# Paired tile loads for the two expert passes: scratch row layout, slot-to-row index arithmetic and load semaphores

A Trainium2 kernel in raw Bass, reviewed for correctness before it was run.

## The reference

~~~python
import numpy as np
import jax
import jax.numpy as jnp
def _softmax(x, axis=-1):
    return jax.nn.softmax(x, axis=axis)
def _gelu(x):
    return jax.nn.gelu(x, approximate=True)
def _silu(x):
    return jax.nn.silu(x)
def _sigmoid(x):
    return jax.nn.sigmoid(x)
def _layernorm(x, axis=-1, eps=1e-05):
    m = jnp.mean(x, axis=axis, keepdims=True)
    v = jnp.var(x, axis=axis, keepdims=True)
    return (x - m) / jnp.sqrt(v + eps)
def _scatter_add(tgt, idx, src, axis=0):
    return tgt.at[idx].add(src)
def _segment_sum(src, seg, n):
    return jax.ops.segment_sum(src, seg, n)
kernel_name = 'mk_prb_d1_jaxref_r8_142960'
def setup_inputs(seed: int=0):
    np.random.seed(seed)
    _w = jnp.asarray
    def _L0_attn_setup():
        import jax, jax.numpy as jnp
        import numpy as np
        D_MODEL = 128
        LN_EPS = 1e-05
        DEN_EPS = 1e-06
        def _layer_norm(x, g, b):
            mu = jnp.mean(x, axis=-1, keepdims=True)
            var = jnp.mean(jnp.square(x - mu), axis=-1, keepdims=True)
            return (x - mu) * jax.lax.rsqrt(var + LN_EPS) * g + b
        key = jax.random.key(seed)
        ks = jax.random.split(key, 7)
        s = 1.0 / np.sqrt(D_MODEL)
        x = jax.random.normal(ks[0], (4, 256, D_MODEL), dtype=jnp.float32)
        qkv_w = jax.random.uniform(ks[1], (D_MODEL, 3 * D_MODEL), jnp.float32, -s, s)
        qkv_b = jax.random.uniform(ks[2], (3 * D_MODEL,), jnp.float32, -s, s)
        gate_w = jax.random.uniform(ks[3], (D_MODEL, D_MODEL), jnp.float32, -s, s)
        gate_b = jax.random.uniform(ks[4], (D_MODEL,), jnp.float32, -s, s)
        ln_g = jnp.ones((D_MODEL,), jnp.float32)
        ln_b = jnp.zeros((D_MODEL,), jnp.float32)
        return {'x': x, 'qkv_w': qkv_w, 'qkv_b': qkv_b, 'gate_w': gate_w, 'gate_b': gate_b, 'ln_g': ln_g, 'ln_b': ln_b}
    _L0_attn_in = _L0_attn_setup()
    def _L0_ffn_setup():
        import jax, jax.numpy as jnp
        import numpy as np
        B, T, D, E, FF, K = (4, 128, 128, 8, 256, 2)
        SINKHORN_ITERS = 3
        def _sinkhorn(log_alpha, iters=SINKHORN_ITERS):
            for _ in range(iters):
                log_alpha = log_alpha - jax.nn.logsumexp(log_alpha, axis=-1, keepdims=True)
                log_alpha = log_alpha - jax.nn.logsumexp(log_alpha, axis=-2, keepdims=True)
            gates = jnp.exp(log_alpha)
            return gates / (jnp.sum(gates, axis=-1, keepdims=True) + 1e-08)
        key = jax.random.key(seed)
        ks = jax.random.split(key, 7)
        scale = 0.02
        return {'x': jax.random.normal(ks[0], (B, T, D), dtype=jnp.float32), 'router_w': jax.random.normal(ks[1], (E, D), dtype=jnp.float32) * scale, 'router_b': jnp.zeros((E,), dtype=jnp.float32), 'temperature': jnp.ones((1,), dtype=jnp.float32) * 0.5, 'wg': jax.random.normal(ks[2], (E, D, FF), dtype=jnp.float32) * scale, 'wp': jax.random.normal(ks[3], (E, D, FF), dtype=jnp.float32) * scale, 'wo': jax.random.normal(ks[4], (E, FF, D), dtype=jnp.float32) * scale}
    _L0_ffn_in = _L0_ffn_setup()
    _d = {'L0_attn_x': _L0_attn_in['x'], 'L0_attn_qkv_w': _L0_attn_in['qkv_w'], 'L0_attn_qkv_b': _L0_attn_in['qkv_b'], 'L0_attn_gate_w': _L0_attn_in['gate_w'], 'L0_attn_gate_b': _L0_attn_in['gate_b'], 'L0_attn_ln_g': _L0_attn_in['ln_g'], 'L0_attn_ln_b': _L0_attn_in['ln_b'], 'L0_ffn_router_w': _L0_ffn_in['router_w'], 'L0_ffn_router_b': _L0_ffn_in['router_b'], 'L0_ffn_temperature': _L0_ffn_in['temperature'], 'L0_ffn_wg': _L0_ffn_in['wg'], 'L0_ffn_wp': _L0_ffn_in['wp'], 'L0_ffn_wo': _L0_ffn_in['wo']}
    _x0 = _d['L0_attn_x']
    _d['L0_attn_x'] = jax.random.normal(jax.random.fold_in(jax.random.key(seed), 1), (8, 1024, 128), dtype=_x0.dtype)
    del _x0
    return _d
def reference(L0_attn_x, L0_attn_qkv_w, L0_attn_qkv_b, L0_attn_gate_w, L0_attn_gate_b, L0_attn_ln_g, L0_attn_ln_b, L0_ffn_router_w, L0_ffn_router_b, L0_ffn_temperature, L0_ffn_wg, L0_ffn_wp, L0_ffn_wo):
    def _L0_attn_ref(x, qkv_w, qkv_b, gate_w, gate_b, ln_g, ln_b):
        import jax, jax.numpy as jnp
        import numpy as np
        D_MODEL = 128
        LN_EPS = 1e-05
        DEN_EPS = 1e-06
        def _layer_norm(x, g, b):
            mu = jnp.mean(x, axis=-1, keepdims=True)
            var = jnp.mean(jnp.square(x - mu), axis=-1, keepdims=True)
            return (x - mu) * jax.lax.rsqrt(var + LN_EPS) * g + b
        B, T, D = x.shape
        xn = _layer_norm(x, ln_g, ln_b)
        qkv = xn @ qkv_w + qkv_b
        q, k, v = jnp.split(qkv, 3, axis=-1)
        gate = jax.nn.sigmoid(xn @ gate_w + gate_b)
        k = k * gate
        q = jax.nn.elu(q) + 1.0
        k = jax.nn.elu(k) + 1.0
        attn = jnp.einsum('btd,bsd->bts', q, k)
        mask = jnp.tril(jnp.ones((T, T), dtype=attn.dtype))
        attn = attn * mask
        out_num = jnp.einsum('bts,bsd->btd', attn, v)
        k_cumsum = jnp.cumsum(k, axis=1)
        out_den = jnp.sum(q * k_cumsum, axis=-1, keepdims=True) + DEN_EPS
        return out_num / out_den
    def _L0_ffn_ref(x, router_w, router_b, temperature, wg, wp, wo):
        import jax, jax.numpy as jnp
        import numpy as np
        B, T, D, E, FF, K = (4, 128, 128, 8, 256, 2)
        SINKHORN_ITERS = 3
        def _sinkhorn(log_alpha, iters=SINKHORN_ITERS):
            for _ in range(iters):
                log_alpha = log_alpha - jax.nn.logsumexp(log_alpha, axis=-1, keepdims=True)
                log_alpha = log_alpha - jax.nn.logsumexp(log_alpha, axis=-2, keepdims=True)
            gates = jnp.exp(log_alpha)
            return gates / (jnp.sum(gates, axis=-1, keepdims=True) + 1e-08)
        temp = jnp.maximum(temperature, 0.1)
        scores = (jnp.einsum('btd,ed->bte', x, router_w) + router_b) / temp
        gates = _sinkhorn(scores)
        topk_vals, topk_idx = jax.lax.top_k(gates, K)
        topk_gates = topk_vals / (jnp.sum(topk_vals, axis=-1, keepdims=True) + 1e-08)
        g = jax.nn.relu(jnp.einsum('btd,edf->btef', x, wg))
        p = jnp.einsum('btd,edf->btef', x, wp)
        all_out = jnp.einsum('btef,efd->bted', g * p, wo)
        gathered = jnp.take_along_axis(all_out, topk_idx[..., None], axis=2)
        expert_out = jnp.sum(gathered * topk_gates[..., None], axis=2)
        return x + expert_out
    x = L0_attn_x
    xn = _layernorm(x, axis=-1)
    x = x + _L0_attn_ref(xn, L0_attn_qkv_w, L0_attn_qkv_b, L0_attn_gate_w, L0_attn_gate_b, L0_attn_ln_g, L0_attn_ln_b) + _L0_ffn_ref(xn, L0_ffn_router_w, L0_ffn_router_b, L0_ffn_temperature, L0_ffn_wg, L0_ffn_wp, L0_ffn_wo)
    return x
_drawn_inputs = setup_inputs
def setup_inputs(seed=0):
    import zlib
    import numpy as np
    out = dict(_drawn_inputs(seed))
    spreads = {'L0_attn_ln_g': (1.0, 0.6), 'L0_attn_ln_b': (0.0, 0.691), 'L0_ffn_router_b': (0.0, 0.8)}
    factors = {'L0_attn_gate_w': 64.0,
     'L0_attn_gate_b': 64.0,
     'L0_ffn_router_w': 8.0,
     'L0_ffn_wg': 8.0,
     'L0_ffn_wp': 8.0,
     'L0_ffn_wo': 8.0,
     'L0_attn_qkv_w': 3.398,
     'L0_attn_qkv_b': 5.718}
    for name, (base, spread) in spreads.items():
        noise = np.random.default_rng([zlib.crc32(name.encode()), seed]).standard_normal(out[name].shape)
        drawn = base * np.exp(spread * noise) if base else spread * noise
        out[name] = jnp.asarray(drawn.astype(out[name].dtype))
    for name, factor in factors.items():
        out[name] = (out[name] * factor).astype(out[name].dtype)
    return out
~~~

## The kernel before

This version passed the check below.

Parts that the change does not touch are left out, as marked.

~~~python
from contextlib import ExitStack
import concourse.bass as bass
from concourse import mybir
F32 = mybir.dt.float32
F32R = mybir.dt.float32r
BF16 = mybir.dt.bfloat16
I32 = mybir.dt.int32
U32 = mybir.dt.uint32
ALU = mybir.AluOpType
ACT = mybir.ActivationFunctionType
AX_X = mybir.AxisListType.X
LN_EPS = 1e-5
DEN_EPS = 1e-6
GATE_EPS = 1e-8
SINKHORN_ITERS = 3
TEMP_MIN = 0.1
BIG = 4.0
def sparse_block_kernel(nc, x, qkv_w, qkv_b, gate_w, gate_b, ln_g, ln_b,
                        router_w, router_b, temperature, wg, wp, wo, out):
    P = nc.NUM_PARTITIONS
    B, T, D = x.shape
    E, _, FF = wg.shape
    C = T // P
    NT = B * C
    G = 4
    GW = G * P
    NG = NT // G
    GB = C // G
    D1 = D + 1
    FB = FF // P
    NTOK = NT * P
    K = E - 1
    K2 = 2 * K
    NE = NT + K - 1
    NB = 20
    AHEAD = 3
    PACK = 8
    NPACK = -(-NE // PACK)
    BASE, Z = slice(0, D), slice(D, 2 * D)
    GATE_UP, TOKEN, GATE_LOW, SLOT_UP = range(2 * D, 2 * D + 4)
    ROW_UP, ROW = 2 * D + 2, 2 * D + 4
    NOWHERE = 2 * NE * P
    assert D == P and C == 8 and GB == 2 and FB == 2 and NE % 2 == 0 and NB % 2 == 0 and K * NT <= 512
    x_view = x.rearrange("b (c p) d -> b p c d", p=P)
    out_rows = out.rearrange("b t d -> (b t) d")
    by_lower = nc.dram_tensor("by_lower", (NE * P, ROW), F32).ap()
    by_upper = nc.dram_tensor("by_upper", (NE * P, ROW_UP), F32).ap()
    with ExitStack() as ctx:
        def sb(name, shape, dt=F32):
            return ctx.enter_context(nc.sbuf_tensor(name, shape, dt))
        def sem(name):
            return ctx.enter_context(nc.semaphore(name))
        def steps(names):
            return [sem(name) for name in names.split()]
        rows = sb("rows", [P, NT, ROW])
        zT = sb("zT", [P, NT, P])
        ident = sb("ident", [P, P])
        ones = sb("ones", [P, P])
        causal = sb("causal", [P, P])
        minus = sb("minus", [P, P])
        blank = sb("blank", [P, ROW])
        w_raw = sb("w_raw", [P, 4 * D])
        w_in = sb("w_in", [P, 4 * D])
        w_sum = sb("w_sum", [P, 4 * D])
        bias_row = sb("bias_row", [P, 4 * D])
# ... lines 66 to 79 left out
        with nc.sbuf_tensor("w_gp", [P, E, 2 * FF], F32) as w_gp:
# ... lines 81 to 98 left out
        rA = sb("rA", [P, NT, E])
        rB = sb("rB", [P, NT, E])
        rC = sb("rC", [P, NT, E])
        rank = sb("rank", [P, E])
# ... lines 103 to 108 left out
            score[:].rearrange("p t e -> p (t e)")[:, a * NT:(a + 1) * NT] for a in range(6))
        class_no = sb("class_no", [P, K])
        tile_no = sb("tile_no", [1, NE])
        before_class = sb("before_class", [K2, K2])
        ones_h = sb("ones_h", [P, P], BF16)
        tile_h = sb("tile_h", [K2, P], BF16)
        before_h = sb("before_h", [P, P], BF16)
        cls = sb("cls", [P, 2, NT])
        member = sb("member", [P, 2, K, NT], BF16)
        tile_before = sb("tile_before", [NT, 2, K, NT], BF16)
        placed = sb("placed", [P, 2, K, NT])
        tile_sum = sb("tile_sum", [NT, K2], BF16)
        class_sum = sb("class_sum", [K2, 1], I32)
        class_tiles = sb("class_tiles", [K2, 1], I32)
        class_tilesf = sb("class_tilesf", [K2, 1])
        class_before = sb("class_before", [K2, K2], BF16)
        slot = sb("slot", [P, 2, NT])
        slot_u = sb("slot_u", [P, NT], U32)
        first_tile = sb("first_tile", [1, 2, K])
        next_first = sb("next_first", [1, K])
        class_len = sb("class_len", [1, K - 1])
        begun = placed[0:1].rearrange("o a k t -> o (a k t)")[:, 0:2 * NE * (K - 1)]\
            .rearrange("o (a n k) -> o a n k", a=2, k=K - 1)
        spare = rA[0:1].rearrange("o t e -> o (t e)")
        entry_cls = spare[:, 0:2 * NPACK * PACK].rearrange("o (a n) -> o a n", a=2)
        shifted = spare[:, 2 * NPACK * PACK:4 * NPACK * PACK].rearrange("o (r k) -> o r k", k=PACK)
        powers = sb("powers", [1, PACK])
        packed = sb("packed", [1, 2 * NPACK])
        packed_no = sb("packed_no", [1, 2 * NPACK], I32)
        need = sb("need", [1, NE])
        need_no = sb("need_no", [1, NE], I32)
        with ExitStack() as early:
            def first(name, shape, dt=F32):
                return early.enter_context(nc.sbuf_tensor(name, shape, dt))
            th = first("th", [P, GW])
            kg = first("kg", [P, GW])
            ek = first("ek", [P, GW])
# ... lines 146 to 154 left out
            rden = first("rden", [P, G])
        row = sb("row", [P, NB, ROW])
        xT_high = sb("xT_high", [P, 2, 2, P], F32R)
        xT_low = sb("xT_low", [P, 2, 2, P], F32R)
        relu = sb("relu", [P, 2, FF])
        h = sb("h", [P, 2, FF])
        hT = sb("hT", [P, 2, FB, P])
        psum = ctx.enter_context(nc.psum_tensor("psum", [P, 8, 512], F32))
        x_in = [sem(f"x_in{b}") for b in range(B)]
        (w_loaded, ew_loaded, const_ready, lower_cleared, upper_cleared, scattered) = steps(
            "w_loaded ew_loaded const_ready lower_cleared upper_cleared scattered")
        (rw_loaded, rw_pe, rw_step, w_scaled, w_summed, w_sum_saved, w_step) = steps(
            "rw_loaded rw_pe rw_step w_scaled w_summed w_sum_saved w_step")
        (stat_step, var_ready, sqrt_out, scale_ready, z_act, z_dve, zT_act, zT_dve, logit_ready, base_done) = steps(
            "stat_step var_ready sqrt_out scale_ready z_act z_dve zT_act zT_dve logit_ready base_done")
        zT_ready = [sem(f"zT_ready{g}") for g in range(NG)]
        (route_dve, route_act, route_pe) = steps("route_dve route_act route_pe")
        (g_ready, k_ready, q_ready, v_ready, th_done, kg_done, ek_done, eq_done, kp_done, qp_done, v_saved) = steps(
            "g_ready k_ready q_ready v_ready th_done kg_done ek_done eq_done kp_done qp_done v_saved")
        (a_ready, a_masked, kt_ready, kt_saved, s_ready, s_saved, o_ready, den_step, row_done) = steps(
            "a_ready a_masked kt_ready kt_saved s_ready s_saved o_ready den_step row_done")
        (w_rounded, w_split, class_counted, len_used, pack_ready) = steps(
            "w_rounded w_split class_counted len_used pack_ready")
        row_in = [sem(f"row_in{q}") for q in range(NB)]
        row_out = [sem(f"row_out{q}") for q in range(NB)]
        (row_turned, xT_rounded, xT_ready, gu_ready, relu_done, h_done, hT_ready, hT_saved, wo_done,
         y_saved, landed) = steps(
            "row_turned xT_rounded xT_ready gu_ready relu_done h_done hT_ready hT_saved wo_done y_saved landed")
        WQ, WK, WV, WG = (slice(i * D, (i + 1) * D) for i in range(4))
        NCONST = 9 + 5 + 6 + 1
        BLOCKS = [(0, 2 * C), (2 * C, 6 * C), (6 * C, NT)]
        DVE_GROUPS = 11
        ROOT_AFTER = 5
        TURN_ORDER = [0, 1, 2, 3, 4, 5, 6, 11, 7, 12, 8, 13, 9, 14, 10, 15]
        DENSE_AHEAD = {4: 4, 5: 1, 6: 1, 9: 1, 12: 1}
        turn_bank = {g: 4 + at % 3 for at, g in enumerate(TURN_ORDER)}
        EARLY = 3
        TABLES_AFTER = 6
        SHIFTED, TOKEN_MAX, DIAG, COL_SHIFTED = 4, 5, 9, 10
        ROUND = 6
        def col_summed(s):
            return COL_SHIFTED + ROUND * s + 2
        MEMBER_STEP = col_summed(SINKHORN_ITERS - 1) + 2 + 16
        TILE_SUM_STEP = MEMBER_STEP + 1
        CLASS_STEP = TILE_SUM_STEP + 4
        PLACED_STEP = CLASS_STEP + 15
        SLOTS_STEP = PLACED_STEP + 3
        TABLES_STEP = SLOTS_STEP + 12
        ROUTE_BANK = 2
        COUNT = slice(K * NT, K * NT + K2)
        FIRST = slice(K * NT + K2, K * NT + 2 * K2)
        PLACES = [(0, ROUTE_BANK), (1, 4)]
        def bank_q(n):
            return 1 if n <= EARLY else 2
        PE_COL_MAX, PE_COL_SPREAD, PE_COL_SUM = 1, 2, 3
        PE_COUNTS = PE_COL_SUM + SINKHORN_ITERS
        PE_CLASSES = PE_COUNTS + 1
        PE_SLOTS = PE_CLASSES + 1
        def states_before(n):
            return (C - 1) * (n // GB) + G * (n % GB)
        def turn_of(n):
            return n // NB + 1
        def load_numbers(engine, ap, top):
            _, numbers = nc.values_load_multi_w_load_instructions(
                ap, engines=[engine], min_val=0, max_val=top, bass_reorder=False,
                skip_runtime_bounds_check_because="eight class numbers below 8 in base 8")
            return numbers
        block = ctx.enter_context(nc.Block())
        @block.sync
        def _(sp):
            for b in range(B):
                sp.dma_start(rows[:, b * C:(b + 1) * C, BASE], x_view[b]).then_inc(x_in[b], 16)
            sp.dma_start(w_gp[:, :, 0:FF], wg.rearrange("e d f -> d e f")).then_inc(ew_loaded, 16)
            sp.dma_start(w_gp[:, :, FF:2 * FF], wp.rearrange("e d f -> d e f")).then_inc(ew_loaded, 16)
            sp.dma_start(w_o[:, :, :, :], wo.rearrange("e (b p) d -> p e b d", p=P)).then_inc(ew_loaded, 16)
            sp.wait_ge(const_ready, NCONST)
            sp.dma_start(by_lower.rearrange("(n p) r -> p n r", p=P),
                         blank[:].unsqueeze(1).to_broadcast([P, NE, ROW])).then_inc(lower_cleared, 16)
            sp.dma_start(by_upper.rearrange("(n p) r -> p n r", p=P),
                         blank[:, 0:ROW_UP].unsqueeze(1).to_broadcast([P, NE, ROW_UP])).then_inc(upper_cleared, 16)
            def load_row(n, source, target):
                q = n % NB
                if n >= NB:
                    sp.wait_ge(row_out[q], 16 * turn_of(n - NB))
                sp.dma_start(target, source).then_inc(row_in[q], 16)
            sp.wait_ge(scattered, 16 * NT)
            for i in range(NE):
                load_row(i, by_lower.rearrange("(t p) r -> t p r", p=P)[i], row[:, i % NB, :])
            sp.wait_ge(route_dve, TABLES_STEP)
            for i in range(NE):
                if i % 2 == 0:
                    sp.wait_ge(landed, sp.value_load(need_no[:, i + 1:i + 2], min_val=1, max_val=NE))
                load_row(NE + i, by_upper.rearrange("(t p) r -> t p r", p=P)[i], row[:, (NE + i) % NB, 0:ROW_UP])
        @block.gpsimd
        def _(pool):
            pool.memset(ones[:], 1.0).then_inc(const_ready, 1)
            pool.memset(ident[:], 0.0).then_inc(const_ready, 1)
            pool.memset(minus[:], -1.0 / P).then_inc(const_ready, 1)
            pool.memset(minus_one[:], -1.0).then_inc(const_ready, 1)
            pool.memset(causal[:], 1.0).then_inc(const_ready, 1)
            pool.memset(ones_h[:], 1.0).then_inc(const_ready, 1)
            pool.memset(tile_h[:], float(P)).then_inc(const_ready, 1)
            pool.memset(before_h[:], 1.0).then_inc(const_ready, 1)
            pool.memset(before_class[:], 1.0).then_inc(const_ready, 1)
            def count_up(target, pattern, base, per_partition=0):
                return pool.iota(target, pattern=pattern, base=base, channel_multiplier=per_partition,
                                 allow_small_or_imprecise_dtypes=True).then_inc(const_ready, 1)
            count_up(rank[:], [[-1, E]], E)
            count_up(class_no[:], [[1, K]], 0)
            count_up(tile_no[:], [[1, NE]], 0)
            count_up(rows[:, :, TOKEN].bitcast(U32), [[P, NT]], 0, 1)
            pool.memset(blank[:], 0.0).then_inc(const_ready, 1)
            pool.wait_ge(const_ready, NCONST - 7)
            pool.affine_select(out=ident[:], in_=ident[:], compare_op=ALU.not_equal, fill=1.0, base=0,
# ... lines 269 to 273 left out
            pool.affine_select(out=before_class[:], in_=before_class[:], compare_op=ALU.is_ge, fill=0.0, base=-1,
                               pattern=[[1, K2]], channel_multiplier=-1).then_inc(const_ready, 1)
            count_up(blank[:, TOKEN:TOKEN + 1].bitcast(U32), [[1, 1]], NOWHERE)
            count_up(blank[:, SLOT_UP:SLOT_UP + 1].bitcast(U32), [[1, 1]], NOWHERE)
            pool.wait_ge(const_ready, NCONST - 1)
            pool.memset(before_class[0:K, K:K2], 0.0).then_inc(const_ready, 1)
            pool.wait_ge(w_loaded, 16 * 6)
            pool.wait_ge(const_ready, NCONST)
            pool.tensor_scalar(b_wide[:], ones[:], b_col[:], 1.0 / P, ALU.mult, ALU.mult)
            pool.tensor_scalar(w_in[:], w_raw[:], g_col[:], None, ALU.mult).then_inc(w_scaled, 1)
            pool.tensor_scalar(bias_row[:], bias_row[:], 1.0 / P, None, ALU.mult).then_inc(w_step, 1)
            pool.wait_ge(w_sum_saved, 1)
            pool.wait_ge(w_step, 1)
# ... lines 287 to 289 left out
            pool.wait_ge(w_step, 3)
            pool.tensor_scalar(w_in[:, WK], w_in[:, WK], 0.5, None, ALU.mult).then_inc(w_step, 1)
            pool.tensor_scalar(w_in[:, WQ], w_in[:, WQ], 1.0 / P, None, ALU.add).then_inc(w_step, 1)
            for k in range(PACK):
                pool.memset(powers[:, k:k + 1], float(E ** k)).then_inc(pack_ready, 1)
            pool.wait_ge(ew_loaded, 48)
            pool.wait_ge(lower_cleared, 16)
            pool.wait_ge(route_dve, SLOTS_STEP)
            for n in range(NG):
                if n < E:
                    pool.tensor_copy(w_high[:, n, :], w_gp[:, n, :]).then_inc(w_rounded, 1)
                    pool.wait_ge(w_rounded, n + 1)
                    pool.tensor_tensor(w_low[:, n, :], w_gp[:, n, :], w_high[:, n, :].bitcast(F32), ALU.subtract)\
                        .then_inc(w_split, 1)
                pool.wait_ge(row_done, n + 1)
                for t in range(n * G, (n + 1) * G):
                    pool.indirect_dma_start(by_lower, bass.IndirectOffsetOnAxis(ap=slot_u[:, t:t + 1], axis=0),
                                            rows[:, t, :], None).then_inc(scattered, 16)
            pool.wait_ge(upper_cleared, 16)
            for n in range(NE):
                q = n % NB
                pool.wait_ge(y_saved, n + 1)
                pool.indirect_dma_start(by_upper, bass.IndirectOffsetOnAxis(
                    ap=row[:, q, SLOT_UP:SLOT_UP + 1].bitcast(U32), axis=0),
                    row[:, q, 0:ROW_UP], None, bounds_check=NE * P - 1, oob_is_err=False).then_inc(row_out[q], 16)
                if n >= AHEAD:
                    pool.wait_ge(row_out[(n - AHEAD) % NB], 16 * turn_of(n - AHEAD))
                    pool.sem_inc(landed, 1)
            for n in range(NE - AHEAD, NE):
                pool.wait_ge(row_out[n % NB], 16 * turn_of(n))
                pool.sem_inc(landed, 1)
            for n in range(NE, 2 * NE):
                q = n % NB
                pool.wait_ge(y_saved, n + 1)
                pool.indirect_dma_start(out_rows, bass.IndirectOffsetOnAxis(
                    ap=row[:, q, TOKEN:TOKEN + 1].bitcast(U32), axis=0),
                    row[:, q, BASE], None, bounds_check=NTOK - 1, oob_is_err=False).then_inc(row_out[q], 16)
            for n in range(2 * NE - NB, 2 * NE):
                pool.wait_ge(row_out[n % NB], 16 * turn_of(n))
        @block.scalar
        def _(act):
            act.dma_start(rw_raw[:], router_w).then_inc(rw_loaded, 16)
            act.dma_start(rb[:], router_b.partition_broadcast(P)).then_inc(rw_loaded, 16)
# ... lines 333 to 348 left out
            for k, (t0, t1) in enumerate(BLOCKS):
# ... lines 350 to 355 left out
                for g in range(t0 // G, last_group + 1):
                    for t in range(g * G, (g + 1) * G):
                        last = act.activation(rows[:, t, Z], rows[:, t, BASE], ACT.Identity,
                                              bias=z_off[:, t:t + 1], scale=r12[:, t:t + 1])
                    last.then_inc(z_act, 1)
# ... lines 361 to 405 left out
            def move_base(n):
                for t in range(n * G, (n + 1) * G):
                    last = act.activation(rows[:, t, BASE], rows[:, t, BASE], ACT.Identity,
                                          bias=base_off[:, t:t + 1], scale=r1p[:, t:t + 1])
                last.then_inc(base_done, 1)
            tanh_gate(0)
            save_v(0)
            act.wait_ge(route_dve, SHIFTED)
            act.activation(rB[:], rA[:], ACT.Exp).then_inc(route_act, 1)
            exp_key(0)
            exp_query(0)
# ... lines 417 to 419 left out
            act.wait_ge(route_dve, COL_SHIFTED)
            act.activation(rB[:], rA[:], ACT.Exp).then_inc(route_act, 1)
            for n in range(NG):
                ahead = n + 1 < NG
# ... lines 424 to 475 left out
        def _(dve):
            def chain_on(signal):
                count = [0]
                def step(ins):
                    count[0] += 1
                    ins.then_inc(signal, 1)
# ... lines 482 to 497 left out
            def block_stats(t0, t1):
# ... lines 499 to 511 left out
                stat_link(dve.tensor_tensor(v2[:, ts], var[:, ts], ra[:, ts], ALU.mult))
                dve.tensor_scalar(va[:, 1, ts], v2[:, ts], LN_EPS, None, ALU.add).then_inc(var_ready, 1)
            def block_scales(k, t0, t1):
                ts = slice(t0, t1)
# ... lines 516 to 525 left out
            def save_zT(g):
                dve.wait_ge(zT_ready[g], 1)
                dve.tensor_scalar(zT[:, g * G:(g + 1) * G, :], psum[:, turn_bank[g], :].rearrange("p (g t) -> p g t", g=G),
                                  1.0, None, ALU.add).then_inc(zT_dve, 1)
            dve.wait_ge(scale_ready, len(BLOCKS))
            for g in range(DVE_GROUPS, NG):
# ... lines 532 to 563 left out
            def mask(n):
                dve.wait_ge(a_ready, n + 1)
                dve.tensor_tensor(scores[:, n % 2], psum[:, 4, :].rearrange("p (g t) -> p g t", g=G),
                                  causal[:].unsqueeze(1).to_broadcast([P, G, P]), ALU.mult).then_inc(a_masked, 1)
            def finish(n):
                dve.wait_ge(o_ready, n + 1)
                o = psum[:, 6:8, 0:2 * D1].rearrange("p b (k x) -> p b k x", x=D1)
                dve.tensor_scalar(den[:].rearrange("p (b k) -> p b k", b=2).unsqueeze(3), o[:, :, :, D:D1],
                                  DEN_EPS, None, ALU.add).then_inc(den_step, 1)
                dve.wait_ge(den_step, 2 * n + 1)
                dve.reciprocal(rden[:], den[:]).then_inc(den_step, 1)
# ... lines 575 to 581 left out
            def shift_tokens():
                dve.wait_ge(logit_ready, NG)
                link(dve.tensor_tensor(score[:], psum[:, 7, :].rearrange("p (t e) -> p t e", e=E), over_e(sq[:, 1, :]),
                                       ALU.mult))
                link(dve.tensor_tensor(rA[:], score[:], rbt[:].unsqueeze(1).to_broadcast([P, NT, E]), ALU.add))
                link(dve.tensor_reduce(t64[:], rA[:], AX_X, ALU.max))
                link(dve.tensor_tensor(rA[:], rA[:], over_e(t64[:]), ALU.subtract))
# ... lines 589 to 591 left out
            def spread_maxima():
                dve.wait_ge(route_act, 1)
                link(dve.tensor_reduce(t64[:], rB[:], AX_X, ALU.add))
                dve.wait_ge(route_pe, PE_COL_MAX)
                step(dve.tensor_reduce(cmax[:], psum[0:NT, ROUTE_BANK, 0:P], AX_X, ALU.max))
                link(dve.reciprocal(u64[:], t64[:]))
                link(dve.tensor_scalar(diag[:], ident[0:NT, 0:NT], cmax[:], None, ALU.mult))
                assert chain[0] == DIAG
            def shift_columns():
# ... lines 601 to 603 left out
            def sum_columns(s):
                if s == 0:
                    dve.wait_ge(route_act, 2)
                link(dve.tensor_tensor(rC[:], rB[:], over_e(u64[:]), ALU.mult))
                link(dve.tensor_reduce(by_b_e(v64[:]), by_batch(rC[:]).rearrange("p b c e -> p b e c"),
                                       AX_X, ALU.add))
# ... lines 610 to 613 left out
            def row_factors():
                link(dve.tensor_tensor(by_batch(rC[:]), by_batch(rB[:]), over_c(v64[:]), ALU.mult))
                link(dve.tensor_reduce(t64[:], rC[:], AX_X, ALU.add))
                link(dve.reciprocal(u64[:], t64[:]))
            ranks = rank[:].unsqueeze(1).to_broadcast([P, NT, E])
            def top(vmax, vrank):
                link(dve.tensor_reduce(vmax, rC[:], AX_X, ALU.max))
# ... lines 621 to 623 left out
            def first_best():
                link(dve.tensor_tensor(by_batch(rC[:]), by_batch(rC[:]), over_c(v64[:]), ALU.mult))
                step(dve.tensor_reduce(t64[:], rC[:], AX_X, ALU.add))
                top(top1, rank1)
            def second_best():
# ... lines 629 to 632 left out
            def members():
                step(dve.tensor_tensor(v64[:], rank1, rank2, ALU.max))
                link(dve.tensor_tensor(u64[:], rank1, rank2, ALU.min))
                step(dve.tensor_scalar(cls[:, 0, :], v64[:], -1.0, float(E), ALU.mult, ALU.add))
                link(dve.tensor_scalar(cls[:, 1, :], u64[:], -1.0, float(E - 1), ALU.mult, ALU.add))
                link(dve.tensor_tensor(member[:], cls[:].unsqueeze(2).to_broadcast([P, 2, K, NT]),
                                       class_no[:].unsqueeze(1).unsqueeze(3).to_broadcast([P, 2, K, NT]),
                                       ALU.is_equal))
                assert chain[0] == MEMBER_STEP, chain[0] - MEMBER_STEP
            def tile_sums():
                dve.wait_ge(route_pe, PE_COUNTS)
                link(dve.tensor_copy(tile_sum[:], psum[0:NT, ROUTE_BANK, COUNT]))
                assert chain[0] == TILE_SUM_STEP
                step(dve.tensor_tensor(tile_before[:].rearrange("t a k u -> t (a k) u"),
                                       tile_sum[:].unsqueeze(2).to_broadcast([NT, K2, NT]),
                                       before_h[0:NT, 0:NT].unsqueeze(1).to_broadcast([NT, K2, NT]), ALU.mult))
            def class_bounds():
                dve.wait_ge(route_pe, PE_CLASSES)
                link(dve.tensor_scalar(class_sum[:], psum[0:K2, ROUTE_BANK, COUNT][:, 0:1], float(P - 1), None, ALU.add))
                link(dve.tensor_scalar(class_tiles[:], class_sum[:], P.bit_length() - 1, None, ALU.arith_shift_right))
                dve.tensor_copy(class_tilesf[:], class_tiles[:]).then_inc(class_counted, 1)
                dve.wait_ge(class_counted, 1)
                link(dve.tensor_scalar(class_before[:], before_class[:], class_tilesf[:], None, ALU.mult))
                assert chain[0] == CLASS_STEP, chain[0] - CLASS_STEP
            def gates():
                step(dve.tensor_scalar(t64[:], t64[:], GATE_EPS, GATE_EPS, ALU.add, ALU.mult))
                step(dve.tensor_tensor(u64[:], top1, top2, ALU.add))
                step(dve.tensor_tensor(is_low, rank1, rank2, ALU.is_gt))
                link(dve.tensor_tensor(is_high, rank1, rank2, ALU.is_lt))
                link(dve.tensor_tensor(u64[:], u64[:], t64[:], ALU.add))
                link(dve.reciprocal(u64[:], u64[:]))
                link(dve.tensor_tensor(u64[:], u64[:], sq[:, 1, :], ALU.mult))
                link(dve.tensor_tensor(u64[:], u64[:], sq[:, 1, :], ALU.mult))
                step(dve.tensor_tensor(top1, top1, u64[:], ALU.mult))
                link(dve.tensor_tensor(top2, top2, u64[:], ALU.mult))
                dve.tensor_tensor(t64[:], is_low, top1, ALU.mult)
                dve.tensor_tensor(v64[:], is_high, top2, ALU.mult)
                step(dve.tensor_tensor(u64[:], is_low, top2, ALU.mult))
                link(dve.tensor_tensor(top1, is_high, top1, ALU.mult))
                dve.tensor_tensor(rows[:, :, GATE_LOW], t64[:], v64[:], ALU.add)
                step(dve.tensor_tensor(rows[:, :, GATE_UP], u64[:], top1, ALU.add))
            def slots():
                dve.wait_ge(route_pe, PE_SLOTS)
                for a, bank in PLACES:
                    link(dve.tensor_tensor(placed[:, a].rearrange("p k t -> p (k t)"), psum[:, bank, 0:K * NT],
                                           member[:, a].rearrange("p k t -> p (k t)"), ALU.mult))
                assert chain[0] == PLACED_STEP, chain[0] - PLACED_STEP
                link(dve.tensor_reduce(slot[:], placed[:].rearrange("p a k t -> p a t k"), AX_X, ALU.add))
                step(dve.tensor_copy(slot_u[:], slot[:, 0, :]))
                link(dve.tensor_copy(rows[:, :, SLOT_UP].bitcast(U32), slot[:, 1, :]))
                assert chain[0] == SLOTS_STEP, chain[0] - SLOTS_STEP
                link(dve.tensor_copy(first_tile[:].rearrange("o a k -> o (a k)"), psum[0:1, ROUTE_BANK, FIRST]))
            dve.scalar_tensor_tensor(base_off[:], m_sum[:, :, 0], -0.5, rs[:, 0, :], ALU.mult, ALU.mult)
            dve.tensor_scalar(r1p[:], rs[:, 0, :], 1.0, None, ALU.add).then_inc(scale_ready, 1)
            shift_tokens()
            gate_key(0)
            spread_maxima()
            shift_columns()
            query(0)
            key(0)
            sum_columns(0)
            mask(0)
            column_factors(0)
            row_factors()
            sum_columns(1)
            gate_key(1)
            column_factors(1)
            row_factors()
# ... lines 701 to 721 left out
            def tables():
                step(dve.tensor_tensor(begun, first_tile[:, :, 1:K].unsqueeze(2).to_broadcast([1, 2, NE, K - 1]),
                                       tile_no[:].unsqueeze(1).unsqueeze(3).to_broadcast([1, 2, NE, K - 1]), ALU.is_le))
                step(dve.memset(next_first[:, K - 1:K], float(NE)))
                link(dve.tensor_copy(next_first[:, 0:K - 1], first_tile[:, 0, 1:K]))
                link(dve.tensor_tensor(class_len[:], next_first[:, 1:K], next_first[:, 0:K - 1], ALU.subtract))
                dve.memset(entry_cls[:, :, NE:], 0.0)
                link(dve.tensor_reduce(entry_cls[:, :, 0:NE], begun, AX_X, ALU.add))
                link(dve.tensor_scalar(entry_cls[:, 1, 0:NE], entry_cls[:, 1, 0:NE], 1.0, None, ALU.add))
                dve.wait_ge(pack_ready, PACK)
                link(dve.tensor_tensor(shifted, entry_cls.rearrange("o a (r k) -> o (a r) k", k=PACK),
                                       powers[:].unsqueeze(1).to_broadcast([1, 2 * NPACK, PACK]), ALU.mult))
                link(dve.tensor_reduce(packed[:], shifted, AX_X, ALU.add))
                step(dve.tensor_copy(packed_no[:], packed[:]))
                dve.tensor_tensor(begun[:, 0], begun[:, 1], class_len[:].unsqueeze(1).to_broadcast([1, NE, K - 1]),
                                  ALU.mult).then_inc(len_used, 1)
                dve.wait_ge(len_used, 1)
                link(dve.tensor_reduce(need[:], begun[:, 0], AX_X, ALU.add))
                link(dve.tensor_scalar(need_no[:], need[:], next_first[:, 0:1], 1.0, ALU.add, ALU.max))
                assert chain[0] == TABLES_STEP, chain[0] - TABLES_STEP
            for n in range(EARLY, NG):
# ... lines 743 to 761 left out
            def save_y(n):
                dve.wait_ge(wo_done, n + 1)
                by = (GATE_LOW, GATE_UP)[n // NE]
                target = row[:, n % NB, BASE]
                dve.scalar_tensor_tensor(target, psum[:, 4 + n % 2, 0:D], row[:, n % NB, by:by + 1], target,
                                         ALU.mult, ALU.add).then_inc(y_saved, 1)
            for a in range(2):
# ... lines 769 to 782 left out
        def _(pe):
# ... lines 784 to 812 left out
            pe.matmul(psum[:, 2, :], b_wide[:], w_raw[:], start=True, stop=False)
            pe.matmul(psum[:, 2, :], minus[:], w_in[:], start=False, stop=True).then_inc(w_summed, 1)
            pe.wait_ge(rw_step, 5)
            for at in range(NG):
# ... lines 817 to 821 left out
            def project(n, what):
# ... lines 823 to 833 left out
                if what == "q":
                    if n <= EARLY:
                        pe.wait_ge(kg_done, n + 1)
                    elif n == EARLY + 1:
                        pe.wait_ge(route_dve, SLOTS_STEP + 1)
                    else:
                        pe.wait_ge(qp_done, n)
# ... lines 841 to 848 left out
            def out_chunk(n, c):
# ... lines 850 to 856 left out
                if cb > 0:
                    pe.wait_ge(s_saved, (C - 1) * b + cb)
                    last = pe.matmul(o, qp[:, n % 2, c, :], state[:, cb, :], start=False, stop=True)
                if c == G - 1:
                    last.then_inc(o_ready, 1)
# ... lines 862 to 891 left out
            def route_places():
                pe.wait_ge(route_dve, CLASS_STEP)
                pe.wait_ge(a_masked, EARLY)
                for a, bank in PLACES:
                    place = psum[:, bank, 0:K * NT]
                    pe.matmul(place, before_h[:], member[:, a].rearrange("p k t -> p (k t)"), start=True, stop=False)
                    pe.matmul(place, ones_h[0:NT, :], tile_before[:, a].rearrange("p k t -> p (k t)"),
                              start=False, stop=False)
                    pe.matmul(place.rearrange("p (k t) -> p k t", t=NT), tile_h[:],
                              class_before[:, a * K:(a + 1) * K].unsqueeze(2).to_broadcast([K2, K, NT]),
                              start=False, stop=True)
                pe.matmul(psum[:, ROUTE_BANK, FIRST], ones_h[0:K2, :], class_before[:], start=True, stop=True)\
                  .then_inc(route_pe, 1)
# ... lines 905 to 910 left out
            for n in range(NG):
# ... lines 912 to 918 left out
                if n == EARLY:
                    pe.wait_ge(route_dve, PLACED_STEP)
                if n > 0:
                    pe.wait_ge(a_masked, n)
# ... lines 923 to 935 left out
                    route_counts()
                add_state(n, 0)
                if n == 0:
                    route_sums(1)
                if ahead:
                    project(n + 1, "q")
                add_state(n, 1)
                if ahead:
                    project(n + 1, "v")
                add_state(n, 2)
                if n == 2:
                    route_places()
                out_chunk(n, 0)
                out_chunk(n, 1)
                add_state(n, 3)
                out_chunk(n, 2)
                out_chunk(n, 3)
            def turn_row(m):
                for k in range(2):
                    n = 2 * m + k
                    pe.wait_ge(row_in[n % NB], 16 * turn_of(n))
                if m >= 2:
                    pe.wait_ge(xT_ready, m - 1)
                for k in range(2):
                    last = pe.transpose(psum[:, 6 + m % 2, k * P:(k + 1) * P], row[:, (2 * m + k) % NB, Z], ident[:])
                last.then_inc(row_turned, 1)
            def up(n, number):
                pe.wait_ge(xT_ready, n // 2 + 1)
                if n >= 2:
                    pe.wait_ge(h_done, n - 1)
                high, low = (w[:, bass.ds(number, 1), :].rearrange("p a f -> p (a f)") for w in (w_high, w_low))
                x_high, x_low = xT_high[:, n // 2 % 2, n % 2, :], xT_low[:, n // 2 % 2, n % 2, :]
                pe.matmul(psum[:, n % 2, :], x_high, high, start=True, stop=False)
                pe.matmul(psum[:, n % 2, :], x_high, low, start=False, stop=False)
                pe.matmul(psum[:, n % 2, :], x_low, high, start=False, stop=True).then_inc(gu_ready, 1)
            def turn(n):
                pe.wait_ge(h_done, n + 1)
                if n >= 2:
                    pe.wait_ge(hT_saved, n - 1)
# ... lines 975 to 1006 left out
_INS = ["L0_attn_x", "L0_attn_qkv_w", "L0_attn_qkv_b", "L0_attn_gate_w", "L0_attn_gate_b", "L0_attn_ln_g",
        "L0_attn_ln_b", "L0_ffn_router_w", "L0_ffn_router_b", "L0_ffn_temperature", "L0_ffn_wg", "L0_ffn_wp",
        "L0_ffn_wo"]
def kernel(**inputs):
    import numpy as np
    import concourse.bacc as bacc
    from concourse.bass_utils import run_bass_kernel_spmd
    nc = bacc.Bacc("TRN2", target_bir_lowering=False, num_devices=1)
    arrays, args = {}, []
    for name in _INS:
        a = np.ascontiguousarray(inputs[name])
        arrays["in_" + name] = a
        args.append(nc.dram_tensor("in_" + name, a.shape, mybir.dt.from_np(a.dtype), kind="ExternalInput").ap())
    shape = arrays["in_L0_attn_x"].shape
    out = nc.dram_tensor("out", shape, F32, kind="ExternalOutput").ap()
# ... lines 1022 to 1025 left out
~~~

## The change

The two expert passes load their token tiles from the DRAM scratch tables two at a time, so each DMA moves 2080 contiguous bytes per partition and the sync queue issues half as many loads. To make a pair contiguous, slot `tile*128 + p` is stored at row `(tile//2)*256 + 2*p + tile%2`. VectorE computes that row number with shifts and masks in the now idle `rB`. `by_upper` takes the full row width, and one `row_in` semaphore serves each pair.

~~~diff
--- before.py
+++ after.py
@@ -37,15 +37,15 @@
     PACK = 8
     NPACK = -(-NE // PACK)
     BASE, Z = slice(0, D), slice(D, 2 * D)
     GATE_UP, TOKEN, GATE_LOW, SLOT_UP = range(2 * D, 2 * D + 4)
-    ROW_UP, ROW = 2 * D + 2, 2 * D + 4
+    ROW = 2 * D + 4
     NOWHERE = 2 * NE * P
     assert D == P and C == 8 and GB == 2 and FB == 2 and NE % 2 == 0 and NB % 2 == 0 and K * NT <= 512
     x_view = x.rearrange("b (c p) d -> b p c d", p=P)
     out_rows = out.rearrange("b t d -> (b t) d")
     by_lower = nc.dram_tensor("by_lower", (NE * P, ROW), F32).ap()
-    by_upper = nc.dram_tensor("by_upper", (NE * P, ROW_UP), F32).ap()
+    by_upper = nc.dram_tensor("by_upper", (NE * P, ROW), F32).ap()
     with ExitStack() as ctx:
         def sb(name, shape, dt=F32):
             return ctx.enter_context(nc.sbuf_tensor(name, shape, dt))
         def sem(name):
@@ -123,8 +123,10 @@
         class_tilesf = sb("class_tilesf", [K2, 1])
         class_before = sb("class_before", [K2, K2], BF16)
         slot = sb("slot", [P, 2, NT])
         slot_u = sb("slot_u", [P, NT], U32)
+        slot_no, odd_tile, row_no = (rB[:].rearrange("p t e -> p (t e)")[:, a * 2 * NT:(a + 1) * 2 * NT].bitcast(U32)
+                                     .rearrange("p (a t) -> p a t", a=2) for a in range(3))
         first_tile = sb("first_tile", [1, 2, K])
         next_first = sb("next_first", [1, K])
         class_len = sb("class_len", [1, K - 1])
         begun = placed[0:1].rearrange("o a k t -> o (a k t)")[:, 0:2 * NE * (K - 1)]\
@@ -174,9 +176,9 @@
         (a_ready, a_masked, kt_ready, kt_saved, s_ready, s_saved, o_ready, den_step, row_done) = steps(
             "a_ready a_masked kt_ready kt_saved s_ready s_saved o_ready den_step row_done")
         (w_rounded, w_split, class_counted, len_used, pack_ready) = steps(
             "w_rounded w_split class_counted len_used pack_ready")
-        row_in = [sem(f"row_in{q}") for q in range(NB)]
+        row_in = [sem(f"row_in{q}") for q in range(NB // 2)]
         row_out = [sem(f"row_out{q}") for q in range(NB)]
         (row_turned, xT_rounded, xT_ready, gu_ready, relu_done, h_done, hT_ready, hT_saved, wo_done,
          y_saved, landed) = steps(
             "row_turned xT_rounded xT_ready gu_ready relu_done h_done hT_ready hT_saved wo_done y_saved landed")
@@ -197,9 +199,9 @@
         MEMBER_STEP = col_summed(SINKHORN_ITERS - 1) + 2 + 16
         TILE_SUM_STEP = MEMBER_STEP + 1
         CLASS_STEP = TILE_SUM_STEP + 4
         PLACED_STEP = CLASS_STEP + 15
-        SLOTS_STEP = PLACED_STEP + 3
+        SLOTS_STEP = PLACED_STEP + 7
         TABLES_STEP = SLOTS_STEP + 12
         ROUTE_BANK = 2
         COUNT = slice(K * NT, K * NT + K2)
         FIRST = slice(K * NT + K2, K * NT + 2 * K2)
@@ -230,22 +232,23 @@
             sp.wait_ge(const_ready, NCONST)
             sp.dma_start(by_lower.rearrange("(n p) r -> p n r", p=P),
                          blank[:].unsqueeze(1).to_broadcast([P, NE, ROW])).then_inc(lower_cleared, 16)
             sp.dma_start(by_upper.rearrange("(n p) r -> p n r", p=P),
-                         blank[:, 0:ROW_UP].unsqueeze(1).to_broadcast([P, NE, ROW_UP])).then_inc(upper_cleared, 16)
-            def load_row(n, source, target):
-                q = n % NB
-                if n >= NB:
-                    sp.wait_ge(row_out[q], 16 * turn_of(n - NB))
-                sp.dma_start(target, source).then_inc(row_in[q], 16)
+                         blank[:].unsqueeze(1).to_broadcast([P, NE, ROW])).then_inc(upper_cleared, 16)
+            def load_rows(m, source):
+                q = 2 * m % NB
+                for n in (2 * m - NB, 2 * m + 1 - NB):
+                    if n >= 0:
+                        sp.wait_ge(row_out[n % NB], 16 * turn_of(n))
+                sp.dma_start(row[:, q:q + 2, :], source).then_inc(row_in[q // 2], 16)
             sp.wait_ge(scattered, 16 * NT)
-            for i in range(NE):
-                load_row(i, by_lower.rearrange("(t p) r -> t p r", p=P)[i], row[:, i % NB, :])
+            lower_pairs, upper_pairs = (by.rearrange("(m p k) r -> m p k r", p=P, k=2) for by in (by_lower, by_upper))
+            for i in range(NE // 2):
+                load_rows(i, lower_pairs[i])
             sp.wait_ge(route_dve, TABLES_STEP)
-            for i in range(NE):
-                if i % 2 == 0:
-                    sp.wait_ge(landed, sp.value_load(need_no[:, i + 1:i + 2], min_val=1, max_val=NE))
-                load_row(NE + i, by_upper.rearrange("(t p) r -> t p r", p=P)[i], row[:, (NE + i) % NB, 0:ROW_UP])
+            for i in range(NE // 2):
+                sp.wait_ge(landed, sp.value_load(need_no[:, 2 * i + 1:2 * i + 2], min_val=1, max_val=NE))
+                load_rows(NE // 2 + i, upper_pairs[i])
         @block.gpsimd
         def _(pool):
             pool.memset(ones[:], 1.0).then_inc(const_ready, 1)
             pool.memset(ident[:], 0.0).then_inc(const_ready, 1)
@@ -310,9 +313,9 @@
                 q = n % NB
                 pool.wait_ge(y_saved, n + 1)
                 pool.indirect_dma_start(by_upper, bass.IndirectOffsetOnAxis(
                     ap=row[:, q, SLOT_UP:SLOT_UP + 1].bitcast(U32), axis=0),
-                    row[:, q, 0:ROW_UP], None, bounds_check=NE * P - 1, oob_is_err=False).then_inc(row_out[q], 16)
+                    row[:, q, :], None, bounds_check=NE * P - 1, oob_is_err=False).then_inc(row_out[q], 16)
                 if n >= AHEAD:
                     pool.wait_ge(row_out[(n - AHEAD) % NB], 16 * turn_of(n - AHEAD))
                     pool.sem_inc(landed, 1)
             for n in range(NE - AHEAD, NE):
@@ -677,10 +680,15 @@
                     link(dve.tensor_tensor(placed[:, a].rearrange("p k t -> p (k t)"), psum[:, bank, 0:K * NT],
                                            member[:, a].rearrange("p k t -> p (k t)"), ALU.mult))
                 assert chain[0] == PLACED_STEP, chain[0] - PLACED_STEP
                 link(dve.tensor_reduce(slot[:], placed[:].rearrange("p a k t -> p a t k"), AX_X, ALU.add))
-                step(dve.tensor_copy(slot_u[:], slot[:, 0, :]))
-                link(dve.tensor_copy(rows[:, :, SLOT_UP].bitcast(U32), slot[:, 1, :]))
+                link(dve.tensor_copy(slot_no, slot[:]))
+                step(dve.tensor_scalar(odd_tile, slot_no, P.bit_length() - 1, 1, ALU.logical_shift_right, ALU.bitwise_and))
+                link(dve.tensor_scalar(row_no, slot_no, P - 1, 1, ALU.bitwise_and, ALU.logical_shift_left))
+                link(dve.scalar_tensor_tensor(row_no, slot_no, 2 * NTOK - 2 * P, row_no, ALU.bitwise_and, ALU.bitwise_or))
+                step(dve.tensor_tensor(slot_u[:], row_no[:, 0, :], odd_tile[:, 0, :], ALU.bitwise_or))
+                link(dve.tensor_tensor(rows[:, :, SLOT_UP].bitcast(U32), row_no[:, 1, :], odd_tile[:, 1, :],
+                                       ALU.bitwise_or))
                 assert chain[0] == SLOTS_STEP, chain[0] - SLOTS_STEP
                 link(dve.tensor_copy(first_tile[:].rearrange("o a k -> o (a k)"), psum[0:1, ROUTE_BANK, FIRST]))
             dve.scalar_tensor_tensor(base_off[:], m_sum[:, :, 0], -0.5, rs[:, 0, :], ALU.mult, ALU.mult)
             dve.tensor_scalar(r1p[:], rs[:, 0, :], 1.0, None, ALU.add).then_inc(scale_ready, 1)
@@ -950,11 +958,9 @@
                 add_state(n, 3)
                 out_chunk(n, 2)
                 out_chunk(n, 3)
             def turn_row(m):
-                for k in range(2):
-                    n = 2 * m + k
-                    pe.wait_ge(row_in[n % NB], 16 * turn_of(n))
+                pe.wait_ge(row_in[2 * m % NB // 2], 16 * turn_of(2 * m))
                 if m >= 2:
                     pe.wait_ge(xT_ready, m - 1)
                 for k in range(2):
                     last = pe.transpose(psum[:, 6 + m % 2, k * P:(k + 1) * P], row[:, (2 * m + k) % NB, Z], ident[:])
~~~

## The check

The check is the build for the chip, then a run in the instruction-level simulator with its race detector on. The run must end, and the outputs must be finite and agree with the reference within bounds. The ways it can end:

A. it passes
B. a data race: two accesses to the same memory (SBUF, PSUM or DRAM) that nothing orders, a PSUM bank conflict among them
C. a semaphore race: a wait that different increments can meet, or an increment or clear that is not ordered with a wait and can change what the wait sees
D. deadlock or hang: instructions wait on each other for ever, whether the build finds the cycle, the simulator stops, or the run times out
E. NaN or inf turns up in an output or on the way
F. wrong values: finite, but they differ from the reference by more than the check allows
G. a read of memory that was never written or still holds another tile's data, or an access out of bounds
H. the build refuses the kernel: no space, an operand or instruction that the hardware rules do not allow, or a check of the builder such as low-precision accumulation
I. the chip stops the program with an error

## The review, before the run

Sizes: NT=64, NE=70, NB=20, P=128, ROW=260, NTOK=8192. Both scratch tables have 8960 rows, which is 35 blocks of 256.

**Index arithmetic.** `"(m p k) r -> m p k r"` places tile 2m+k, partition p, at row 256m+2p+k.
- `odd_tile` is (s>>7)&1, and the first `row_no` is (s&127)<<1.
- The mask `2 * NTOK - 2 * P` is 16128 = 0x3F00, bits 8 to 13. The largest slot, 8959, is below 16384, so no high bit is lost.
- The three parts occupy disjoint bits, so OR joins them, and the map is a bijection on 0..8959.
- Example: s=389 (tile 3, p=5) gives 256+10+1=267, which is m=1, p=5, k=1.
- Unfilled rows keep `NOWHERE`=17920, which is never transformed and lies beyond both `bounds_check` limits.

**Scratch in `rB`.** Three views of 128 words use 384 of 512 columns. ScalarE writes `rB` by its two Exps; the visible reads are in `spread_maxima`, `sum_columns` and `row_factors`, all earlier on VectorE's linked chain. `spare` lies in `rA` and the six small views in `score`, so neither overlaps.

**Step counts.** After `PLACED_STEP` the links and steps are reduce, copy, odd, low part, high part, `slot_u` and `SLOT_UP`. That is 7, matching `SLOTS_STEP = PLACED_STEP + 7`. `odd_tile` is only stepped, but the following links wait past its count before it is read. The tail to `TABLES_STEP` is still 12. Pool waits for `SLOTS_STEP`, hence for both index writes.

**Load semaphores.** `2 * m % NB // 2` equals m%10. Load m raises `row_in[m%10]` by 16, and `turn_of(2*m)` is m//10+1, so PE waits for exactly that load. Load m+10 follows `row_out` of both earlier rows, which follows `y_saved` and PE's wait on load m. Two loads therefore never share a semaphore in flight. q is even and q+2 is at most 20.

**Reuse of `row`.** Both previous rows' `row_out` are awaited before a pair is overwritten: `for n in (2 * m - NB, 2 * m + 1 - NB)`. PE's transpose, `save_y` and the Pool scatter all precede those increments.

**Deadlock.** `turn_row` already waited for both rows of a pair, and the second row already needed `row_out` of 2m+1-20. The `landed` wait reads the same `need_no` entry, 2i+1, as before. No new wait edge appears beyond loading the first row with the second.

**DRAM ordering.** All `by_lower` scatters finish before loads start (`scattered`, 16*NT). An upper pair covers the same two tiles as before, so `landed` protects the same writers. Clearing covers all rows and columns whatever the layout.

**Width and initialisation.** `by_upper` is cleared, scattered and loaded at 260 columns. The loaded row has all 260 initialised, including the unused `GATE_LOW` and `SLOT_UP`. No SBUF is added. Source and destination are both [128, 2, 260].

**Operand rules.** The two-op `tensor_scalar` calls use only bit operations on uint32. The old kernel already passed an integer immediate to an `arith_shift_right`.

The place that deserves the least trust is `scalar_tensor_tensor(row_no, slot_no, 2 * NTOK - 2 * P, row_no, ALU.bitwise_and, ALU.bitwise_or)`. Every visible earlier use of this instruction is fp32 arithmetic. The Trainium skill page on DVE scalar operands says that in raw-bit mode an immediate is a raw 32-bit pattern. If the builder encoded 16128 as a float, the pattern would be 0x467C0000. ANDed with a slot below 16384 that gives 0, and every token would land in rows 0..255. A refusal of the integer immediate is the other possibility. Nothing visible shows either treatment, and the integer immediate on `tensor_scalar` suggests that bit operations get integer constants.

A smaller doubt is a hidden line that still indexes `row_in[n % NB]` or names `ROW_UP`. The visible consumers reach `row` through PE's ordering and need neither.

Chances: A 0.70, B 0.04, C 0.02, D 0.03, E 0.01, F 0.07, G 0.02, H 0.10, I 0.01.

Forecast: A

## The result

The version passed the check. It also gave the right result on a Trainium2 chip.

## An earlier try

An earlier version of this change was refused by the build:

~~~text
ValueError: Not accumulating in float32! This might be a precision bug. Fix or silence `with nc.allow_low_precision(reason=...):`
  line 1027, in kernel: sparse_block_kernel(nc, *args, out)
  line 478, in sparse_block_kernel: @block.vector
  line 726, in _: slots()
  line 683, in slots: link(dve.tensor_reduce(slot[:], placed[:].rearrange("p a k t -> p a t k"), AX_X, ALU.add))
~~~

From that version to this one:

~~~diff
--- before.py
+++ after.py
@@ -116,22 +116,22 @@
         cls = sb("cls", [P, 2, NT])
         member = sb("member", [P, 2, K, NT], BF16)
         tile_before = sb("tile_before", [NT, 2, K, NT], BF16)
         placed = sb("placed", [P, 2, K, NT])
         tile_sum = sb("tile_sum", [NT, K2], BF16)
         class_sum = sb("class_sum", [K2, 1], I32)
         class_tiles = sb("class_tiles", [K2, 1], I32)
         class_tilesf = sb("class_tilesf", [K2, 1])
         class_before = sb("class_before", [K2, K2], BF16)
-        slot = sb("slot", [P, 2, NT], I32)
-        odd_tile = sb("odd_tile", [P, 2, NT], I32)
-        row_no = sb("row_no", [P, 2, NT], I32)
+        slot = sb("slot", [P, 2, NT])
         slot_u = sb("slot_u", [P, NT], U32)
+        slot_no, odd_tile, row_no = (rB[:].rearrange("p t e -> p (t e)")[:, a * 2 * NT:(a + 1) * 2 * NT].bitcast(U32)
+                                     .rearrange("p (a t) -> p a t", a=2) for a in range(3))
         first_tile = sb("first_tile", [1, 2, K])
         next_first = sb("next_first", [1, K])
         class_len = sb("class_len", [1, K - 1])
         begun = placed[0:1].rearrange("o a k t -> o (a k t)")[:, 0:2 * NE * (K - 1)]\
             .rearrange("o (a n k) -> o a n k", a=2, k=K - 1)
         spare = rA[0:1].rearrange("o t e -> o (t e)")
         entry_cls = spare[:, 0:2 * NPACK * PACK].rearrange("o (a n) -> o a n", a=2)
         shifted = spare[:, 2 * NPACK * PACK:4 * NPACK * PACK].rearrange("o (r k) -> o r k", k=PACK)
         powers = sb("powers", [1, PACK])
@@ -194,19 +194,19 @@
         TABLES_AFTER = 6
         SHIFTED, TOKEN_MAX, DIAG, COL_SHIFTED = 4, 5, 9, 10
         ROUND = 6
         def col_summed(s):
             return COL_SHIFTED + ROUND * s + 2
         MEMBER_STEP = col_summed(SINKHORN_ITERS - 1) + 2 + 16
         TILE_SUM_STEP = MEMBER_STEP + 1
         CLASS_STEP = TILE_SUM_STEP + 4
         PLACED_STEP = CLASS_STEP + 15
-        SLOTS_STEP = PLACED_STEP + 6
+        SLOTS_STEP = PLACED_STEP + 7
         TABLES_STEP = SLOTS_STEP + 12
         ROUTE_BANK = 2
         COUNT = slice(K * NT, K * NT + K2)
         FIRST = slice(K * NT + K2, K * NT + 2 * K2)
         PLACES = [(0, ROUTE_BANK), (1, 4)]
         def bank_q(n):
             return 1 if n <= EARLY else 2
         PE_COL_MAX, PE_COL_SPREAD, PE_COL_SUM = 1, 2, 3
         PE_COUNTS = PE_COL_SUM + SINKHORN_ITERS
@@ -675,21 +675,22 @@
                 dve.tensor_tensor(rows[:, :, GATE_LOW], t64[:], v64[:], ALU.add)
                 step(dve.tensor_tensor(rows[:, :, GATE_UP], u64[:], top1, ALU.add))
             def slots():
                 dve.wait_ge(route_pe, PE_SLOTS)
                 for a, bank in PLACES:
                     link(dve.tensor_tensor(placed[:, a].rearrange("p k t -> p (k t)"), psum[:, bank, 0:K * NT],
                                            member[:, a].rearrange("p k t -> p (k t)"), ALU.mult))
                 assert chain[0] == PLACED_STEP, chain[0] - PLACED_STEP
                 link(dve.tensor_reduce(slot[:], placed[:].rearrange("p a k t -> p a t k"), AX_X, ALU.add))
-                step(dve.tensor_scalar(odd_tile[:], slot[:], P.bit_length() - 1, 1, ALU.arith_shift_right, ALU.bitwise_and))
-                link(dve.tensor_scalar(row_no[:], slot[:], P - 1, 1, ALU.bitwise_and, ALU.logical_shift_left))
-                link(dve.scalar_tensor_tensor(row_no[:], slot[:], -2 * P, row_no[:], ALU.bitwise_and, ALU.bitwise_or))
+                link(dve.tensor_copy(slot_no, slot[:]))
+                step(dve.tensor_scalar(odd_tile, slot_no, P.bit_length() - 1, 1, ALU.logical_shift_right, ALU.bitwise_and))
+                link(dve.tensor_scalar(row_no, slot_no, P - 1, 1, ALU.bitwise_and, ALU.logical_shift_left))
+                link(dve.scalar_tensor_tensor(row_no, slot_no, 2 * NTOK - 2 * P, row_no, ALU.bitwise_and, ALU.bitwise_or))
                 step(dve.tensor_tensor(slot_u[:], row_no[:, 0, :], odd_tile[:, 0, :], ALU.bitwise_or))
                 link(dve.tensor_tensor(rows[:, :, SLOT_UP].bitcast(U32), row_no[:, 1, :], odd_tile[:, 1, :],
                                        ALU.bitwise_or))
                 assert chain[0] == SLOTS_STEP, chain[0] - SLOTS_STEP
                 link(dve.tensor_copy(first_tile[:].rearrange("o a k -> o (a k)"), psum[0:1, ROUTE_BANK, FIRST]))
             dve.scalar_tensor_tensor(base_off[:], m_sum[:, :, 0], -0.5, rs[:, 0, :], ALU.mult, ALU.mult)
             dve.tensor_scalar(r1p[:], rs[:, 0, :], 1.0, None, ALU.add).then_inc(scale_ready, 1)
             shift_tokens()
             gate_key(0)
~~~

## Which parts matter

Each of these was run through the same check:

- the change without its part at lines 178 to 178 (from `row_in = [sem(f"row_in{q}") for q in range(NB)]`) of the kernel before: passed the check

## Why

**Row numbers.** `lower_pairs` and `upper_pairs` use `"(m p k) r -> m p k r"`, so tile 2m+k, partition p sits at row 256m + 2p + k.
- The code builds exactly that from slot s: `odd_tile` is bit 7 of s, the first `row_no` is the low seven bits moved up by one, and the mask `2 * NTOK - 2 * P` = 16128 keeps bits 8 to 13.
- The fields never overlap, so `ALU.bitwise_or` adds them, and each block of 256 slots maps onto the same 256 rows.
- Bit 13 is needed: NE = 70 tiles give slots up to 8959, and those from 8192 on carry it. A mask of `NTOK - 2 * P` would fold those slots onto low rows (not run).

**Dtype of the slot sum.** The earlier try decides this point. There `slot` was I32, and the build refused `tensor_reduce(slot[:], ...)` with "Not accumulating in float32!".
- This version keeps `slot` in F32 and converts with `dve.tensor_copy(slot_no, slot[:])`. That costs one more link, hence `PLACED_STEP + 7` instead of 6.
- The sum is exact: `member` is one-hot over the classes, and slot numbers lie far below 2^24.
- The same edit also replaced `arith_shift_right`, changed the mask from `-2 * P`, and moved the scratch into `rB`. No run shows whether any of those was needed.

**Scratch in `rB`.** The three views take 384 of its 512 columns.
- VectorE's visible reads of ScalarE's Exp results come earlier in the same linked chain, and `sum_columns(0)` waits for `route_act` 2 before using the second Exp.
- A view on a buffer whose values were still to be read would have overwritten them (not run).

**One semaphore per pair.** Load m raises `row_in[m % 10]` by 16, and PE waits for 16·(m//10+1).
- The 70 loads give seven per semaphore. Load m+10 waits for `row_out` of both rows of load m, which comes after `y_saved` and so after PE has consumed load m.
- The Trainium skill's page "DMA: Bandwidth & Descriptors" warns that with two DMAs in flight on one semaphore a wait can pass before the earlier one has fully landed. Waiting for both rows rules that out.
- Waiting only for row 2m−20 would let the load overwrite the second row while it may still be in use (not run).

**The part left out.** With `row_in` still holding NB semaphores, the kernel also passed. Only the first ten are indexed, so the shorter list is tidiness and not a condition for correctness.

**Second pass.** The wait on `need_no[:, 2 * i + 1:2 * i + 2]` is the one the old loop made at each even tile.
- It still covers the right writers, because the new map never moves a slot out of its block of two tiles.
- `NE % 2 == 0` in the assert keeps any pair from straddling the two passes.

**Width.** A pair is loaded into `row[:, q:q + 2, :]`, so `by_upper` must have 260 columns. It is cleared, scattered and loaded at that width, and no column is read unwritten.

**Not settled.** The definition of `link` and the calls of `turn_row` and `save_y` are among the lines left out. That they order as described is read from the visible calls and from the passing run.

## On a chip

This version was also run on a Trainium2 chip and gave the right result, so the integer immediates and the paired DMAs work there as in the simulator. What stays open is whether timing-dependent orderings hold on every run, since the number of chip runs is not shown; for that the argument rests on the waits in the code.

## The review in hindsight

The forecast of A was right. The steps that decided it were the bit-field count (0x3F00 against the largest slot 8959), the count of seven steps to `SLOTS_STEP`, and the reduction of the pair semaphore to m%10 with `turn_of(2*m)` = m//10+1. All three agree with the code.

The place given the least trust, the immediate 16128 in `scalar_tensor_tensor`, was harmless: the build accepted it and the values were right. The review said openly that nothing visible showed how that immediate is encoded, and it put H at 0.10.

The review did not discuss the dtype of `slot`, and for this version it did not have to: `slot = sb("slot", [P, 2, NT])`, whose default dtype is F32, and its `tensor_reduce` are unchanged from the kernel before, which passed the build. The earlier try, which made `slot` I32, is the one that was refused there.

## What to carry to other kernels

When index arithmetic moves to integer tiles, check the destination dtype of every reduction that feeds it: here the build refused an int32 sum, and the passing version sums in float32 and copies to integers afterwards. When a layout is permuted, show that the new index is a bijection over the full range, the highest bit included, and that it keeps each element inside the block that existing waits protect. When DMAs are merged and share fewer semaphores, check that a reload waits for every buffer it overwrites, and check that two loads are never in flight on one semaphore where a wait takes less than their total.
